# A change to a kernel

A Trainium2 kernel in Tile. Each change is traced through the code before it is run; then its result is given, and at the end why.

## The inputs

From the reference program:

~~~python
kernel_name = 'mk_cond_seq_d4_seqx_r2_1ec00c'
~~~

The reference program's inputs, by name, type and shape:

~~~text
x: float32 [8, 512, 512]
condB_dt: float32 [8]
itok_B_34_63: int32 [8]
fside_Bx16xSxS_0: float32 [8, 16, 512, 512]
itok_B_0_7: int32 [8]
condB_safetyscore: float32 [8]
mask_Bx1xSxS_bk0: bool [8, 1, 512, 512]
L0_cond_A_grid: float32 [2, 512, 512]
L0_cond_B_grid: float32 [3, 512, 512]
L1_cond_W_ada: float32 [512, 1024]
L1_cond_b_ada: float32 [1024]
L1_cond_Wq: float32 [512, 512]
L1_cond_bq: float32 [512]
L1_cond_Wk: float32 [512, 512]
L1_cond_bk: float32 [512]
L1_cond_Wv: float32 [512, 512]
L1_cond_bv: float32 [512]
L1_cond_Wo: float32 [512, 512]
L1_cond_bo: float32 [512]
L1_cond_W1: float32 [512, 2048]
L1_cond_b1: float32 [2048]
L1_cond_W2: float32 [2048, 512]
L1_cond_b2: float32 [512]
L1_cond_g2: float32 [512]
L1_cond_beta2: float32 [512]
L2_cond_Wi: float32 [8, 512, 2048]
L2_cond_bi: float32 [8, 2048]
L2_cond_Wo: float32 [8, 2048, 512]
L2_cond_bo: float32 [8, 512]
L2_cond_gamma: float32 [8, 512]
L2_cond_beta: float32 [8, 512]
L3_cond_U: float32 [512, 32]
L3_cond_V: float32 [512, 32]
L3_cond_safety_bias: float32 [512]
L3_cond_gate_w1: float32 [128, 512]
L3_cond_gate_b1: float32 [128]
L3_cond_gate_w2: float32 [1, 128]
L3_cond_gate_b2: float32 [1]
L3_cond_resp_w: float32 [512, 32]
L3_cond_resp_b: float32 [512]
~~~

## The kernel

This version passes the check below. Parts that the changes do not touch are left out, as marked.

~~~python
import math
from contextlib import ExitStack
import numpy as np
import concourse.bass as bass
import concourse.tile as tile
from concourse import mybir
from concourse.masks import make_identity
from concourse._compat import with_exitstack
F32 = mybir.dt.float32
BF16 = mybir.dt.bfloat16
I32 = mybir.dt.int32
U8 = mybir.dt.uint8
# ... lines 13 to 16 left out
NB = 8
S = 512
D = 512
P = 128
# ... lines 21 to 24 left out
NJ = FF // P
# ... lines 26 to 33 left out
def fused_kernel(ctx: ExitStack, tc: tile.TileContext, a: dict):
    nc = tc.nc
    const = ctx.enter_context(tc.tile_pool(name="const", bufs=1))
    small = ctx.enter_context(tc.tile_pool(name="small", bufs=4))
    xp = ctx.enter_context(tc.tile_pool(name="xp", bufs=1))
# ... lines 39 to 49 left out
        return xp.tile([P, R, D], F32, name=f"x{b}", tag=f"x{b % 4}", bufs=1)
    xt = {0: x_home(0)}
    wo8 = ctx.enter_context(tc.tile_pool(name="w8", bufs=1))
# ... lines 53 to 73 left out
        xp.tile([P, KC, D], F32, name=f"wada{h}", tag=f"x{2 + h}", bufs=1) for h in range(2)
# ... lines 75 to 135 left out
    dram = ctx.enter_context(tc.tile_pool(name="x1_dram", bufs=1, space=bass.MemoryType.DRAM))
# ... lines 137 to 153 left out
    grid = grid_stage(
        tc, a, const, small, dram, xt[0], mhalf, ident, load_wada, load_w, load_rows, embed,
# ... lines 156 to 159 left out
    b1 = const.tile([P, NJ], F32, name="b1")
    def load_late():
        for t, v in ((g2[:, 0, :], "g2"), (g2[:, 1, :], "beta2"), (b1, "b1")):
            tc.keep_in_program_order(nc.sync.dma_start(t, a[v]))
    wl3 = const.tile([P, KC, RK], F32, name="wl3")
    x1d = [dram.tile([P, R, D], F32, name=f"x1d_{b}") for b in range(NB)]
    first = attention_stage(
        tc, a, small, xp, xt, x_home, x1d, grid, ident, sc1, shift, io, wo8, w, (bqk, bvc, bo),
        g2, mhalf, load_w, load_late,
    )
    mlp_stage(tc, a, small, xp, io, wo8, x1d, ident, eidx, sigs, layernorm, rstd_of, phalf, wl3, g2, b1, first)
def w8(pool, name):
    return pool.tile([P, KC, D], F32, name=name, tag="w8", bufs=4)
# ... lines 173 to 179 left out
):
# ... lines 181 to 188 left out
    with ExitStack() as ctx:
        cp = ctx.enter_context(tc.tile_pool(name="coef", bufs=1))
        gp = ctx.enter_context(tc.tile_pool(name="edge", bufs=1))
# ... lines 192 to 204 left out
        N = n * len(blocks)
# ... lines 206 to 212 left out
        with tc.tile_pool(name="raw", bufs=1) as rp:
            a0, b0, a1, b1 = (
                rp.tile([P, R, D], F32, name=k) for k in ("a0", "b0", "a1", "b1")
# ... lines 216 to 230 left out
            halves = slice(0, 2), slice(2, 4)
            for h in halves:
                rows_in(b1, a["B"][1], h)
                rows_in(a1, a["A"][1], h)
# ... lines 235 to 258 left out
            for h in halves:
                tt(ca[:, h, :], b1[:, h, :], a1[:, h, :], ALU.add)
                tt(cb[:, h, :], b1[:, h, :], a1[:, h, :], ALU.subtract)
            tt(cc, b0, b1, ALU.add)
# ... lines 263 to 317 left out
        ):
            coefs[m] = dram.tile([S + 2 * o, D], F32, name=f"coef_{m}")
            pin(
                nc.gpsimd.dma_start(
                    coefs[m][o : o + S, :].rearrange("(p r) j -> p r j", r=R), w
# ... lines 323 to 326 left out
            if m in "qg":
                pin(nc.gpsimd.dma_start(coefs[m][S + 1 : S + 2, :], w[P - 1 : P, R - 1, :]))
# ... lines 329 to 378 left out
        pp = gp.tile([N, 3, W], F32, name="pp")
        tt(pp, ec[:, 0:3, C], fe[:, 0:3, C], ALU.mult)
        stt(pp, te, -0.5, pp, ALU.mult, ALU.add)
# ... lines 382 to 384 left out
        stt(se, pp[:, 0, :], 3.0, pp[:, 2, :], ALU.mult, ALU.add)
        stt(se, pp[:, 1, :], -4.0, se, ALU.mult, ALU.add)
# ... lines 387 to 449 left out
    return dict(coefs=coefs, gab=gab, gte=gte, dth=dth, xed=xed)
def attention_stage(
    tc, a, small, xp, xt, x_home, x1d, grid, ident, sc1, shift, io, wo8, w, rows,
    g2, mhalf, load_w, load_late,
):
    nc = tc.nc
    with ExitStack() as ctx:
        wp = ctx.enter_context(tc.tile_pool(name="aw", bufs=1, reuse_waits="tile"))
        pp = ctx.enter_context(tc.tile_pool(name="ap", bufs=2, reuse_waits="tile"))
        ps = ctx.enter_context(tc.tile_pool(name="a_ps", bufs=1, space=PSUM, reuse_waits="tile"))
# ... lines 460 to 472 left out
        def mask_in(b, r):
            mu = pp.tile([P, S], U8, name=f"mu_{b}_{r}", tag="mu", bufs=2)
            pin(nc.sync.dma_start(mu, a["mask"][b, 0].rearrange("(p r) k -> r p k", r=R)[r]))
            mask[b, r] = mu
        def mask_out(b, r):
            m = pp.tile([P, S], BF16, name=f"mk_{b}_{r}", tag=f"mk{r}", bufs=1)
# ... lines 479 to 483 left out
        def x1_in(b, c):
            tag, bufs = ("tr", 2) if b or c < 2 else (f"s{c}", 1)
            tr = ps.tile([P, R, P], F32, name=f"xtr_{b}_{c}", tag=tag, bufs=bufs)
            for r in range(R):
                tp(tr[:, r, :], xt[b][:, r, c * P : (c + 1) * P])
            t = io.tile([P, S], F32, name=f"x1_{b}_{c}", tag="x1", bufs=4)
# ... lines 490 to 496 left out
        def x1_back(b, r):
# ... lines 498 to 500 left out
            pin(
                nc.vector.tensor_tensor(
                    xt[b][:, r, :], tr.rearrange("p c f -> p (c f)"), bo, ALU.add
# ... lines 504 to 510 left out
        def q_block(b, c, tag="m"):
            pr = ps.tile([P, S], F32, name=f"pq_{b}_{c}", tag=tag)
            half = block(
                pr, lambda k: w["Wq"][:, k, c * P : (c + 1) * P], lambda k: x1s[b, k]
            )
            yield half(0)
            yield half(1)
            t = pp.tile([P, S], F32, name=f"qt_{b}_{c}", tag="qt")
            pin(
                nc.vector.tensor_scalar(
                    t.rearrange("f (r p) -> f r p", r=R), pr.rearrange("f (p r) -> f r p", r=R),
                    bqk[:, 0, c : c + 1], QSCALE, ALU.add, ALU.mult,
                )
            )
            qs[b, c] = t
        def k_block(b, c, tag="m", turn=None):
            pr = ps.tile([P, S], F32, name=f"pk_{b}_{c}", tag=tag)
            for k in range(KC):
                mm(
                    pr, w["Wk"][:, k, c * P : (c + 1) * P], x1s[b, k], k == 0, k == KC - 1
                )
                if k == 1 or k == (2 if turn else 3):
                    yield
                if turn and k == 2:
                    turn(0)
                    turn(1)
            t = pp.tile([P, S], F32, name=f"kt_{b}_{c}", tag="kt")
            pin(nc.scalar.activation(t, pr, AF.Identity, bias=bqk[:, 1, c : c + 1]))
            ks[b, c] = t
            if turn:
                turn(2)
                turn(3)
        def v_block(b, m, tag="m", bufs=1):
# ... lines 544 to 549 left out
            yield half(0)
            yield half(1)
# ... lines 552 to 554 left out
        def o_block(b, r, tag="m"):
            o = ps.tile([P, D], F32, name=f"o_{b}_{r}", tag=tag)
            half = block(
                o, lambda k: cts[b, k][:, r * P : (r + 1) * P], lambda k: w["Wo"][:, k, :]
            )
            yield half(0)
            yield half(1)
            pin(nc.vector.tensor_tensor(xt[b][:, r, :], o, xt[b][:, r, :], ALU.add))
# ... lines 563 to 567 left out
        def coef(n, key, p):
            if key == "e":
                t = xt[n][:, 2 * p : 2 * p + 2, :]
            else:
                tag, bufs = ("gq", 2) if key == "q" else ("gc", 3)
                t = pp.tile([P, 2, D], F32, name=f"g{key}_{n}_{p}", tag=tag, bufs=bufs)
            rows, o = grid["coefs"][key], 2 * p
            if key == "g":
                rows = rows[2 : S + 2, :]
            elif key == "q" and p == 2:
                rows, o = rows[2 : S + 2, :], 2
            else:
                rows = rows[0:S, :]
            pin(nc.sync.dma_start(t, rows.rearrange("(p r) j -> p r j", r=R)[:, o : o + 2, :]))
            gs[n, key, p] = t
        def grid_f(n):
            f = pp.tile([P, R + 2, D], F32, name=f"gf_{n}", tag="gf", bufs=1)
# ... lines 585 to 592 left out
        def grid_loads(n, j):
            if j == -2:
                xt[n] = x_home(n)
                grid_f(n)
            for k, key, p in (
# ... lines 598 to 600 left out
            ):
                if j == k:
                    coef(n, key, p)
        def grid_gate(i):
            t = gs.pop("last", None)
            if t is not None:
                g = small.tile([P, 1], F32, name=f"gate_{i}", tag="gate", bufs=2)
                pin(nc.gpsimd.tensor_tensor(g, t, t, ALU.add))
        def grid_ghosts(n):
            f = gs[n, "f"]
            m1 = small.tile([P, R, 2, 4], F32, name=f"m1_{n}", tag="gm1", bufs=1)
            m2 = small.tile([P, R + 2, 2, 3], F32, name=f"m2_{n}", tag="gm2", bufs=1)
            def times(out, x, y):
                pin(nc.vector.tensor_tensor(out, x, y, ALU.mult))
            for i in range(2):
                o = 508 * i
                times(m1[:, :, i, :], grid["gab"][:, :, i, :], f[:, 1 : R + 1, o : o + 4])
                o = 509 * i
                times(m2[:, :, i, :], grid["gte"][:, :, i, :], f[:, :, o : o + 3])
            e1 = small.tile([P, R, 2], F32, name=f"e1_{n}", tag="ge1", bufs=2)
            e2 = small.tile([P, R + 2, 2], F32, name=f"e2_{n}", tag="ge2", bufs=1)
            pin(nc.vector.tensor_reduce(e1, m1, AX.X, ALU.add))
            pin(nc.vector.tensor_reduce(e2, m2, AX.X, ALU.add))
            gv(e1, e1, e2[:, 2 : R + 2, :], ALU.add)
            gv(e1, e1, e2[:, 0:R, :], ALU.subtract)
            gs[n, "ghost"] = e1
        def grid_op(n, op):
            key, p = op[0], int(op[1])
            f = gs[n, "f"]
            rows = slice(2 * p, 2 * p + 2)
            e = xt[n][:, rows, :] if p < 2 else None
            if key == "q":
                t = gs[n, "q", p]
                gv(t, t, f[:, rows, :], ALU.mult)
            elif key in "egcab":
                o = 2 * p + dict(e=0, g=2).get(key, 1)
                t = gs[n, key, p]
                gv(t, t, f[:, o : o + 2, :], ALU.mult)
            elif key == "w":
                t = gs[n, "q", p]
                gv(t, gs[n, "q", p + 1], t, ALU.subtract)
            elif key in "CG":
                gv(e, e, gs.pop((n, key.lower(), p)), ALU.add)
            elif key == "+":
                gv(e[:, :, L], e[:, :, L], gs[n, "q", p][:, :, M], ALU.add)
            elif key == "-":
                gv(e[:, :, M], e[:, :, M], gs.pop((n, "q", p))[:, :, L], ALU.subtract)
            elif key == "A":
                gv(e[:, :, M], e[:, :, M], gs.pop((n, "a", p))[:, :, L], ALU.add)
            elif key == "B":
                gv(e[:, :, L], e[:, :, L], gs.pop((n, "b", p))[:, :, M], ALU.add)
            elif key == "x":
                ends = e[:, :, 0 : D : D - 1]
                gv(ends, ends, gs[n, "ghost"][:, rows, :], ALU.add)
                pin(
                    nc.vector.scalar_tensor_tensor(
                        e, e, grid["dth"][:, n : n + 1], f[:, 2 * p + 1 : 2 * p + 3, :],
                        ALU.mult, ALU.add,
                    )
                )
                gs["last"] = e[:, 0, 0:1]
                pin(nc.scalar.activation(e, e, AF.Relu))
                x, k = ((xt[n][0:1, 0, :], n), (xt[n][P - 1 : P, R - 1, :], NB + n))[p]
                pin(nc.scalar.dma_start(x, grid["xed"][k : k + 1, :]))
            elif key == "s":
                st = small.tile([P, 2, 6], F32, name=f"gst_{n}_{p}", tag="gst", bufs=2)
                mv = small.tile([P, 2, 2], F32, name=f"gmv_{n}_{p}", tag="gmv", bufs=2)
                rs = small.tile([P, 2], F32, name=f"grs_{n}_{p}", tag="grs", bufs=2)
                for r in range(2):
                    pin(nc.vector.bn_stats(st[:, r, :], e[:, r, :]))
                    pin(nc.vector.bn_aggr(mv[:, r, :], st[:, r, :]))
                gs[n, "st"] = mv, rs
            elif key == "n":
                mv, rs = gs[n, "st"]
                sh = small.tile([P, 2], F32, name=f"gsh_{n}_{p}", tag="gsh", bufs=2)
                pin(
                    nc.vector.scalar_tensor_tensor(sh, mv[:, :, 0], -1.0, rs, ALU.mult, ALU.mult)
                )
                for r in range(2):
                    pin(
                        nc.scalar.activation(
                            e[:, r, :], e[:, r, :], AF.Identity, bias=sh[:, r : r + 1],
                            scale=rs[:, r : r + 1],
                        )
                    )
# ... lines 686 to 692 stand in the diff
            if "|" in ops and not (late and early):
                ops = ops.split("|")[late]
            elif not late:
                ops = ""
            for op in ops.replace("|", "").split():
                if op == "hh":
                    grid_ghosts(n)
                else:
                    grid_op(n, op)
        def grid_pow(n, j):
            if j in (12, 15):
                mv, rs = gs[n, "st"]
                pin(nc.gpsimd.tensor_scalar(rs, mv[:, :, 1], LN_EPS, None, ALU.add))
                pin(nc.gpsimd.tensor_tensor(rs, rs, mhalf[:, 0:2], ALU.pow))
        def grid_step(i, f):
            for n in range(1, NB):
                j = i - (16 * (n - 1) - 8)
                if -2 <= j <= 16:
                    f(n, j)
        head, h0, hT0, wi0 = {}, {}, {}, {}
        def head_load(t):
# ... lines 714 to 721 stand in the diff
            st = small.tile([P, R, 6], F32, name="h0_st", tag="h0_st", bufs=1)
            mv = small.tile([P, R, 2], F32, name="h0_mv", tag="h0_mv", bufs=1)
            for r in range(R):
                pin(nc.vector.bn_stats(st[:, r, :], head["x"][:, r, :]))
                pin(nc.vector.bn_aggr(mv[:, r, :], st[:, r, :]))
            rs = small.tile([P, R], F32, name="h0_r", tag="h0_r", bufs=1)
            pin(nc.gpsimd.tensor_scalar(rs, mv[:, :, 1], LN_EPS, None, ALU.add))
            pin(nc.gpsimd.tensor_tensor(rs, rs, mhalf, ALU.pow))
            sh = small.tile([P, R], F32, name="h0_s", tag="h0_s", bufs=1)
            pin(nc.gpsimd.tensor_tensor(sh, mv[:, :, 0], rs, ALU.mult))
            pin(nc.gpsimd.tensor_scalar(sh, sh, -1.0, None, ALU.mult))
            head["rs"], head["sh"] = rs, sh
        def head_norm(r):
            rs = head["rs"]
            h0[r] = io.tile([P, D], F32, name=f"h0_{r}", tag=f"v{r}", bufs=2)
            pin(
                nc.scalar.activation(
                    h0[r], head["x"][:, r, :], AF.Identity, bias=head["sh"][:, r : r + 1],
                    scale=rs[:, r : r + 1],
                )
            )
        def head_turn(c):
            hT0[c] = io.tile([P, S], F32, name=f"hT0_{c}", tag="x1", bufs=4)
            tr = ps.tile([P, R, P], F32, name=f"h0tr_{c}", tag="m")
            for r in range(R):
                tp(tr[:, r, :], h0[r][:, c * P : (c + 1) * P])
            pin(
                nc.vector.tensor_scalar(
                    hT0[c], tr.rearrange("f r p -> f (r p)"), g2[:, 0, c : c + 1],
                    g2[:, 1, c : c + 1], ALU.mult, ALU.add,
                )
            )
# ... lines 754 to 759 stand in the diff
            if b == 0:
                if t == 0:
                    homes = (("m", 1), ("tr", 2), ("tr", 2), ("ctx", 1))
                    for m in range(4):
                        jobs.append(v_block(0, m, *homes[m]))
                        jobs.append(grid_early(j) for j in (m + 3,))
                    jobs.append(grid_early(7) for _ in range(1))
                    jobs.append(mask_out(0, r) for r in (2, 3))
                elif t == 2:
                    jobs.append(add_bv() for _ in range(1))
# ... lines 770 to 781 stand in the diff
                turn = (lambda c: x1_in(n, c)) if t == 9 else None
                jobs.append(k_block(b, t // 4 + 1, turn=turn))
            elif t in (2, 3, 6, 7):
                if b:
                    jobs.append(o_block(b - 1, (2, 3, 6, 7).index(t)))
            elif t == 11:
                jobs.append(q_block(n, 0))
            elif t == 13:
                jobs.append(k_block(n, 0))
            else:
                jobs.append(v_block(n, (10, 12, 14, 15).index(t)))
            if n < NB:
                if t in (11, 12, 13, 14):
                    jobs.append(x1_back(n, t - 11) for _ in range(1))
                if t >= 12:
                    jobs.append(load_mask(n, t - 12) for _ in range(1))
            elif t == 8:
                jobs.append(head_stats() for _ in range(1))
            elif t in (10, 11):
                jobs.append(head_norm(r) for r in (2 * t - 20, 2 * t - 19))
            elif t >= 12:
                jobs.append(head_turn(t - 12) for _ in range(1))
            for j in jobs:
                yield from j
        bias, ss, sums = {}, {}, {}
        pts, ctxs = {}, {}
        def load_bias(b, c, r):
            for u in range(2):
                hp = 2 * c + u
                bt = pp.tile([P, 2, S], F32, name=f"bt_{b}_{r}_{hp}", tag="bt", bufs=8)
                pin(
                    nc.sync.dma_start(
                        bt,
                        a["bias"][b, 2 * hp : 2 * hp + 2].rearrange("h (p r) k -> r p h k", r=R)[r],
                    )
                )
                bias[b, c, r, u] = bt
        def add_mask(b, c, r):
            for u in range(2):
                bt = bias[b, c, r, u]
                pin(
                    nc.gpsimd.tensor_tensor(
                        bt, bt, mask[b, r][:, None, :].to_broadcast([P, 2, S]), ALU.add
                    )
                )
        def scores(b, c, r):
            for i in range(4):
                s = ps.tile([P, S], F32, name=f"s_{b}_{c}_{r}_{i}", tag=f"s{i}")
                o = i * HD
                mm(
                    s, qs[b, c][o : o + HD, r * P : (r + 1) * P], ks[b, c][o : o + HD, :],
                    True, True,
                )
                ss[i] = s
            sums[b, c, r] = pp.tile([P, 4], F32, name=f"sums_{b}_{c}_{r}", tag="sums", bufs=8)
        def softmax(b, c, r, u):
            bt = bias[b, c, r, u]
            for i in range(2):
                h = 2 * u + i
                mn = small.tile([P, 1], F32, name=f"mn_{b}_{c}_{r}_{h}", tag=f"mn{h}")
                pin(
                    nc.vector.tensor_tensor_reduce(
                        bt[:, i, :], ss[h], bt[:, i, :], -1.0, 3.0e38, ALU.add, ALU.min, mn
                    )
                )
                pin(
                    nc.scalar.activation(
                        bt[:, i, :], bt[:, i, :], AF.Exp, bias=mn, scale=-1.0,
                        accum_out=sums[b, c, r][:, h : h + 1],
                    )
                )
        def turned(b, c, r, u):
            bt = bias.pop((b, c, r, u))
            for i in range(2):
                h = 2 * u + i
                if r % 2 == 0:
                    pts[b, c, r // 2, h] = pp.tile(
                        [P, KC, 2, P], F32, name=f"pt_{b}_{c}_{r}_{h}", tag=f"pt{h}", bufs=1
                    )
                pt = pts[b, c, r // 2, h]
                tr = ps.tile([P, KC, P], F32, name=f"tr_{b}_{c}_{r}_{h}", tag="tr", bufs=2)
# ... lines 863 to 869 stand in the diff
        def values(b, c, g):
            if g == 0:
                ctxs[b, c] = ps.tile([P, R, P], F32, name=f"ctx_{b}_{c}", tag="ctx")
            cx = ctxs[b, c]
            p4 = [pts.pop((b, c, g, i)) for i in range(4)]
            for k in range(KC):
                for i in range(4):
                    h = 4 * c + i
                    mm(
                        cx[i * HD : (i + 1) * HD, 2 * g : 2 * g + 2, :],
                        vs[b, k][:, h * HD : (h + 1) * HD], p4[i][:, k, :, :],
                        k == 0, k == KC - 1,
                    )
        def inverse(b, c, r):
            rs = small.tile([P, 4], F32, name=f"rs_{b}_{c}_{r}", tag="rs")
            pin(nc.vector.reciprocal(rs, sums.pop((b, c, r))))
            rw = pp.tile([P, 4, HD], F32, name=f"rw_{b}_{c}_{r}", tag="rw", bufs=4)
            pin(nc.scalar.copy(rw, rs[:, :, None].to_broadcast([P, 4, HD])))
            sums["w", b, c, r] = rw
        def divide(b, c):
            rb = ps.tile([P, R, P], F32, name=f"rb_{b}_{c}", tag="tr", bufs=2)
            for r in range(R):
# ... lines 892 to 898 stand in the diff
                )
            )
            cts[b, c] = ct
        def drain(jobs):
            for _ in jobs:
                pass
        units = [(b, c, r) for b in range(NB) for c in range(KC) for r in range(R)]
        n = len(units)
        mask_in(0, 0)
        grid_loads(1, -2)
        load_bias(*units[0])
        load_w("Wv")
        grid_loads(1, -1)
        mask_in(0, 1)
        load_bias(*units[1])
        load_w("Wo")
        for c in range(KC):
            x1_in(0, c)
        grid_early(0)
        mask_out(0, 0)
        pin(nc.scalar.copy(bvr, bvc[:, :, None].to_broadcast([P, KC, P])))
        add_mask(*units[0])
        drain(q_block(0, 0))
        grid_early(1)
        drain(k_block(0, 0, "ctx"))
        mask_out(0, 1)
        load_bias(*units[2])
        mask_in(0, 2)
        mask_in(0, 3)
        load_late()
        grid_early(2)
        scores(*units[0])
        for i in range(n + 2):
            now = units[i] if i < n else None
            old = units[i - 1] if 1 <= i <= n else None
            two = units[i - 2] if i >= 2 else None
            jobs = fill(now[0], 4 * now[1] + now[2]) if now else iter(())
            grid_gate(i)
            if i + 1 < n:
                add_mask(*units[i + 1])
            grid_step(i - 1, grid_pow)
            pair = two and two[2] % 2 == 1
            if pair:
                values(two[0], two[1], two[2] // 2)
            for u in range(2):
                if old:
                    turned(*old, u)
                if now:
                    softmax(*now, u)
                next(jobs, None)
            drain(jobs)
            split = pair and two[2] == R - 1
            if split:
                grid_step(i, lambda n, j: grid_sums(n, j, late=False))
                divide(two[0], two[1])
            if old:
# ... lines 955 to 964 stand in the diff
                scores(*units[i + 1])
        for r in range(R):
            drain(o_block(NB - 1, r, ("m", "s0", "s1", "s2")[r]))
        nc.sync.dma_start(x1d[NB - 1], xt[NB - 1])
        head_load(16)
        return wi0, head["x"], hT0
def mlp_stage(tc, a, small, xp, io, wo8, x1d, ident, eidx, sigs, layernorm, rstd_of, phalf, wl3, g2, b1, first):
    nc = tc.nc
    H = 256
    NG = 4
    pin = tc.keep_in_program_order
    with ExitStack() as ctx:
        wp = ctx.enter_context(tc.tile_pool(name="fw", bufs=1, reuse_waits="tile"))
        ap = ctx.enter_context(tc.tile_pool(name="fa", bufs=2, reuse_waits="tile"))
        ps = ctx.enter_context(tc.tile_pool(name="f_ps", bufs=2, space=PSUM, reuse_waits="tile"))
        dp = ctx.enter_context(tc.tile_pool(name="x2_dram", bufs=1, space=bass.MemoryType.DRAM))
        x2d = [dp.tile([P, R, D], F32, name=f"x2d_{b}") for b in range(NB)]
        def mm(out, lhsT, rhs, start, stop):
            pin(nc.tensor.matmul(out, lhsT=lhsT, rhs=rhs, start=start, stop=stop))
        def tp(out, src, idn=ident):
            pin(nc.tensor.transpose(out, src, idn))
        def add(out, x, y, op=ALU.add):
            pin(nc.vector.tensor_tensor(out, x, y, op))
        def gadd(out, x, y, op=ALU.add):
            pin(nc.gpsimd.tensor_tensor(out, x, y, op))
        def quad(t, i, j):
            return t[:, 2 * i : 2 * i + 2, H * j : H * j + H]
        n = 2 * RK
        sb = ap.tile([P, D], F32, name="sb", tag="gamma")
        qm = ap.tile([n, D], F32, name="qm", tag="gamma")
        below = wp.tile([n, RK], F32, name="below")
        qbs = {}
        def square(src, other, tag):
            junk = ap.tile([n, D], F32, name=f"junk_{tag}", tag="tmp", bufs=4)
            s = small.tile([n, 1], F32, name=f"{tag}_s", tag=f"{tag}_s")
            pin(nc.vector.tensor_tensor_reduce(junk, src, other, 1.0, 0.0, ALU.mult, ALU.add, s))
            return s
        def inverse_norm(n2):
            d = small.tile([n, 1], F32, name="gs_d", tag="gs_d")
            pin(nc.gpsimd.tensor_tensor(d, n2, phalf[:n], ALU.pow))
            pin(nc.vector.tensor_scalar(d, d, GS_EPS, None, ALU.add))
            r = small.tile([n, 1], F32, name="gs_r", tag="gs_r")
            pin(nc.vector.reciprocal(r, d))
            return r
        def gs_a(i):
            qb = ap.tile([n, D], F32, name=f"qb_{i}", tag="beta", bufs=2)
            for o in (0, RK):
                pin(
                    nc.gpsimd.dma_start(
                        qb[o : o + RK, :], qm[o + i : o + i + 1, None, :].to_broadcast([1, RK, D])
                    )
                )
            qbs[i] = qb
        def gs_b(i):
            qb = qbs.pop(i)
            n2 = square(qb, qb, "gn")
            dot = square(qm, qb, "gd")
            r = inverse_norm(n2)
            al = small.tile([n, 1], F32, name=f"al_{i}", tag="gs_al")
            pin(nc.vector.tensor_scalar(al, dot, r, r, ALU.mult, ALU.mult))
            pin(nc.vector.tensor_tensor(al, al, below[:, i : i + 1], ALU.mult))
            pin(nc.vector.scalar_tensor_tensor(qm, qb, al, qm, ALU.mult, ALU.add))
            if i + 1 < RK:
                gs_a(i + 1)
        lr = {}
        def low_rank(part):
            if part == 0:
                r = inverse_norm(square(qm, qm, "gn"))
                pin(nc.vector.tensor_scalar(qm, qm, r, None, ALU.mult))
            elif part == 1:
                tr = ps.tile([P, KC, n], F32, name="qtr", tag="tr")
                for c in range(KC):
                    tp(tr[:, c, :], qm[:, c * P : (c + 1) * P], ident[:n, :n])
                lr["qd"] = ap.tile([P, KC, n], F32, name="qd", tag="beta", bufs=2)
                pin(nc.vector.tensor_copy(lr["qd"], tr))
            elif part == 2:
                qd = lr["qd"]
                pg = ps.tile([RK, RK], F32, name="pg", tag="tr")
                for c in range(KC):
                    mm(pg, qd[:, c, RK:n], qd[:, c, RK:n], c == 0, c == KC - 1)
                lr["g"] = small.tile([RK, RK], F32, name="gram", tag="gram", bufs=1)
                pin(nc.vector.tensor_copy(lr["g"], pg))
            elif part == 3:
# ... lines 1048 to 1121 left out
        def load_extra(q):
# ... lines 1123 to 1126 left out
            for n_, bufs in (("bo_e", 1), ("gamma", 2), ("beta", 2)):
                t = ap.tile([P, D], F32, name=f"{n_}_{q}", tag=n_, bufs=bufs)
                nc.sync.dma_start(t, a[n_][one, :].to_broadcast([P, D]))
                rows.append(t)
# ... lines 1131 to 1136 left out
        def load_x(q):
            xs[q] = w8(wo8, f"x_{q}")
            nc.sync.dma_start(xs[q], x1d[q] if q < NB else x2d[q - NB])
# ... lines 1140 to 1163 left out
        def turn(q, c):
            t = io.tile([P, S], F32, name=f"bt_{q}_{c}", tag="x1", bufs=4)
# ... lines 1166 to 1202 left out
        def w_quads(q, g, f, hold=False):
            w = wis[q][g]
            A = {(i, j): quad(w, j, i) for i in range(2) for j in range(2)}
            s1, s2, s4 = (
                ap.tile([P, 2, H], F32, name=f"ws{i}_{q}_{g}", tag="ws", bufs=6) for i in (1, 2, 4)
            )
            f(s1, A[1, 0], A[1, 1])
            f(s2, s1, A[0, 0], ALU.subtract)
# ... lines 1211 to 1215 left out
            wss[q, g] = {
                "A00": A[0, 0], "A01": A[0, 1], "A11": A[1, 1], "S3": A[1, 0],
                "S1": s1, "S2": s2, "S4": s4,
# ... lines 1219 to 1222 left out
        def run(q, hooks):
            def go(s):
                for f in hooks.get(s, []):
                    f()
            func = AF.Gelu_apprx_sigmoid if q < NB else AF.Gelu
            bi = b1 if q < NB else extra[q][0]
# ... lines 1229 to 1236 left out
            for g in range(NG):
# ... lines 1238 to 1251 left out
                for m, (an, bn) in enumerate(L1):
# ... lines 1253 to 1261 left out
                    p.append(u)
# ... lines 1263 to 1265 left out
                    elif m == 1:
                        add(out[0, 0], p[1], u1)
                    elif m == 2:
# ... lines 1269 to 1272 left out
                    elif m == 3:
                        u3 = ap.tile([P, 2, H], F32, name=f"u3_{q}_{g}", tag="tmp", bufs=4)
                        add(u3, p[3], u2)
                    elif m == 4:
                        add(out[1, 1], p[4], u3)
                        add(u2, p[4], u2)
                    elif m == 5:
                        add(out[1, 0], p[5], u3)
                        gelu(1)
                    elif m == 6:
# ... lines 1283 to 1339 left out
        def tail_norm(q, rows):
            if q not in outs:
                outs[q] = dict(
# ... lines 1343 to 1354 left out
        def tail_turn(q, rows, cs):
            cols = extra[q][2]
            t = outs[q]
            if cs[0] == 0:
                t["sum"] = small.tile([P, KC], F32, name=f"pool_{q}_{rows[0]}", tag="pool")
                t["pooled"].append(t["sum"])
# ... lines 1361 to 1385 left out
        def gate(q):
# ... lines 1387 to 1393 left out
            pin(nc.vector.tensor_scalar(h1, pg, 1.0 / S, gb1, ALU.mult, ALU.add))
# ... lines 1395 to 1428 left out
        def at(hooks, s, f, *args):
            hooks.setdefault(s, []).append(lambda: f(*args))
# ... lines 1431 to 1436 left out
        for q in range(NQ):
            hooks = {}
            nx = q + 1 if q + 1 < NQ else None
            at(hooks, 0, load_wo, q)
            if nx:
                if nx >= NB:
                    at(hooks, 45, load_extra, nx)
                at(hooks, 2, load_x, nx)
                for g in range(NG):
                    at(hooks, 7 * (g + 1), load_wi, nx, g)
            if 1 <= q <= NB:
                at(hooks, 4, lambda q=q: nc.sync.dma_start(x2d[q - 1], xs[q - 1]))
            at(hooks, 2 if q else 26, add_row, q)
            at(hooks, 7, w_quads, q, 2, gadd)
            at(hooks, 14, w_quads, q, 3, gadd)
            for g in range(NG):
                at(hooks, 18 + 2 * g, t13, q, g)
            if nx:
                if nx < NB:
                    at(hooks, 33, norm, nx)
                for c in range(KC):
                    at(hooks, 41 + 2 * c, turn, nx, c)
                at(hooks, 50, b_quads, nx)
                at(hooks, 46, w_quads, nx, 0, gadd)
                at(hooks, 50, w_quads, nx, 1, gadd)
            if q < NB:
                for i, s in enumerate((4, 18, 30, 53) if q else (18, 24, 30, 53)):
                    at(hooks, s, gs_b, 4 * q + i)
            if q == 0:
                at(hooks, 8, gs_a, 0)
                at(hooks, 10, load_constants)
                at(hooks, 38, constants)
            if q == NB:
                for i, s in enumerate((5, 11, 14, 16, 20)):
                    at(hooks, s, low_rank, i)
            elif q > NB:
                every = range(R)
                o = q - 1
                at(hooks, 8, tail_norm, o, every)
                for c in range(KC):
                    at(hooks, 29 + 2 * c, tail_turn, o, every, [c])
                at(hooks, 37, tail_gamma, o, every)
                at(hooks, 38, tail_feats, o, every)
                at(hooks, 39, gate, o)
                at(hooks, 41, strength, o)
                at(hooks, 42, add_beta, o)
                for r in range(R):
                    at(hooks, 45, tail_sum, o, r)
                    at(hooks, (47, 48, 49, 51)[r], tail_add, o, r)
            if q == NQ - 1:
                half = range(0, 2)
                at(hooks, 49, tail_norm, q, half)
                for c in range(KC):
                    at(hooks, 51 + c, tail_turn, q, half, [c])
                at(hooks, 55, tail_feats, q, half)
                at(hooks, 55, tail_gamma, q, half)
# ... lines 1493 to 1513 left out
        pin(nc.vector.tensor_scalar(h1, pg, 1.0 / S, gb1, ALU.mult, ALU.add))
# ... lines 1515 to 1540 left out
def lay_out(i):
# ... lines 1542 to 1545 left out
    for A_, B_ in ((A, B), (A[:, ::-1], B[:, ::-1])):
        sides.append(np.concatenate([A_[0, :3], B_[0, :4], B_[2, :3], A_[1, :1], B_[1, :1]]))
    arrays = {
# ... lines 1549 to 1557 left out
        "edge_f": np.concatenate([x[:, :4], x[:, : S - 5 : -1]]),
# ... lines 1559 to 1563 left out
        "b1": columns(i["L1_cond_b1"]),
# ... lines 1565 to 1586 left out
def kernel(**inputs):
# ... lines 1588 to 1595 left out
    aps["out"] = nc.dram_tensor("out_0", (NB, S, D), F32, kind="ExternalOutput").ap()
# ... lines 1597 to 1600 left out
~~~

## The check

Each version is built for the chip and then run in the instruction-level simulator with its race detector on. The run must end, and the outputs must be finite and agree with the reference within bounds. A version can fail by a data race, a semaphore race, a deadlock, NaN or inf, wrong values, a read of memory that it has not written, or a refusal by the build. The simulator fills memory that was never written with NaN and refuses most reads of bytes that still belong to an earlier tile. Tile gives a tile its slot at its first write; tiles of one tag take their slots in the order in which the code first writes them, while other ready work may be reordered; a deadlock over slots is found when the kernel is built.

## Change 1, to the kernel above

~~~diff
--- before.py
+++ after.py
@@ -686,7 +686,7 @@
         GRID = {
             0: "q0 q1", 1: "e0 | w0", 2: "c0 hh C0", 3: "+0", 4: "-0 g0", 5: "G0 |", 6: "a0 A0",
             7: "b0 B0", 8: "x0 q2", 9: "e1 | w1 c1", 10: "C1 +1", 11: "-1 g1", 12: "G1 s0",
-            13: "a1 | n0 A1 b1", 14: "B1 x1", 15: "s1", 16: "n1",
+            13: "a1 | A1 b1", 14: "B1 x1", 15: "n0 s1", 16: "n1",
         }
         def grid_sums(n, j, late=True, early=True):
             ops = GRID.get(j, "")
@@ -714,8 +714,8 @@
             if t == 1:
                 head["x"] = w8(wo8, "x_0")
                 nc.sync.dma_start(head["x"], x1d[0])
-            if t in (3, 5, 11, 16):
-                g = (3, 5, 11, 16).index(t)
+            if t in (3, 5, 15, 16):
+                g = (3, 5, 15, 16).index(t)
                 wi0[g] = xp.tile([P, KC, D], F32, name=f"w1_{g}", tag=f"x{g}", bufs=1)
                 load_w1(nc, wi0[g], a, g)
         def head_stats():
@@ -754,6 +754,16 @@
         def grid_early(j):
             grid_sums(1, j)
             grid_loads(1, j)
+        def halves(b):
+            for g in (
+                q_block(b, 1), k_block(b, 1), q_block(b, 2), k_block(b, 2), o_block(b - 1, 0),
+                q_block(b, 3), k_block(b, 3), *(o_block(b - 1, r) for r in (1, 2, 3)),
+            ):
+                next(g)
+                yield
+                for _ in g:
+                    pass
+                yield
         def fill(b, t):
             n = b + 1
             jobs = []
@@ -770,12 +780,11 @@
                 elif t in (3, 4, 6, 7):
                     jobs.append(x1_back(0, (3, 4, 6, 7).index(t)) for _ in range(1))
             if n == NB:
-                at = dict(q=(0, 4, 9), k=(1, 6, 10), o=(2, 3, 7, 8))
-                for key, f in (("q", q_block), ("k", k_block)):
-                    if t in at[key]:
-                        jobs.append(f(b, at[key].index(t) + 1))
-                if t in at["o"]:
-                    jobs.append(o_block(b - 1, at["o"].index(t)))
+                if t == 0:
+                    head["fill"] = halves(b)
+                jobs.append(
+                    next(head["fill"], None) for _ in range(2 if t in (0, 7, 8, 11) else 1)
+                )
             elif t in (0, 4, 8):
                 jobs.append(q_block(b, t // 4 + 1))
             elif t in (1, 5, 9):
@@ -863,7 +872,12 @@
                 for k in range(KC):
                     tp(tr[:, k, :], bt[:, i, k * P : (k + 1) * P])
                 t = 4 * c + r
-                if i == 0 and not (u == 0 and (t in (1, 3, 4, 5, 7, 9, 15) or (b == 0 and t < 8))):
+                scalar = i == 1 or (
+                    u == 0 and (t in (1, 3, 4, 5, 7, 9, 15) or (b == 0 and t < 8))
+                )
+                if b == NB - 1:
+                    scalar = i == 1 and u == 0
+                if not scalar:
                     pin(nc.vector.tensor_copy(pt[:, :, r % 2, :], tr))
                 else:
                     pin(nc.scalar.copy(pt[:, :, r % 2, :], tr))
@@ -892,7 +906,8 @@
                 tp(rb[:, r, :], sums.pop(("w", b, c, r)).rearrange("p h d -> p (h d)"))
             rbs = pp.tile([P, S], F32, name=f"rbs_{b}_{c}", tag="rbs", bufs=1)
             pin(nc.scalar.copy(rbs, rb.rearrange("f r p -> f (r p)")))
-            ct = pp.tile([P, S], F32, name=f"ct_{b}_{c}", tag="ct", bufs=5)
+            tag, bufs = (("gq", 2), ("gc", 3))[c // 2] if b == NB - 1 else ("ct", 5)
+            ct = pp.tile([P, S], F32, name=f"ct_{b}_{c}", tag=tag, bufs=bufs)
             pin(
                 nc.vector.tensor_tensor(
                     ct, ctxs.pop((b, c)).rearrange("f r p -> f (r p)"), rbs, ALU.mult
@@ -955,10 +970,10 @@
                 inverse(*old)
             if i + 3 < n:
                 load_bias(*units[i + 3])
+            if now and now[0] and now[1:] == ((2, 1) if now[0] < NB - 1 else (3, 3)):
+                nc.sync.dma_start(x1d[now[0] - 1], xt[now[0] - 1])
             if now and now[0] == NB - 1:
                 head_load(4 * now[1] + now[2])
-            if now and now[0] and now[1:] == (2, 1):
-                nc.sync.dma_start(x1d[now[0] - 1], xt[now[0] - 1])
             grid_step(i, lambda n, j: grid_sums(n, j, early=not split))
             grid_step(i, grid_loads)
             if i + 1 < n:
~~~

### Trace

1. The hunks, in order.
   - GRID: `n0` moves from j=13 to the front of j=15, before `s1`. Tags gst, gmv, grs, gsh; tile xt[n].
   - `head_load`: the third trip moves from t=11 to t=15. Tile w1_2, tag x2.
   - New generator `halves(b)`: ten block generators, each cut in two steps. PSUM tag "m".
   - `fill`: for the last batch (n == NB, b = 7) one or two steps of `halves` per unit replace whole blocks.
   - `turned`: chooses Vector or Scalar for the PSUM copy of `tr`.
   - `divide`: ct of batch 7 goes to tags gq and gc.
   - Main loop: the x1d[6] store moves to unit (3,3) and now precedes `head_load`.

2. Does `n0` at j=15 still find its statistics? `s0` at j=12 sets `gs[n, "st"] = mv, rs`. `grid_step(i - 1, grid_pow)` runs with j=12 one unit later and makes rs. At j=15 the ops run left to right, so `mv, rs = gs[n, "st"]` reads the p=0 pair before `s1` replaces it. The pow for j=15 then handles p=1, and `n1` at j=16 reads that. gst, gmv and grs each have two slots for two live tiles. For n the value j=15 falls at t=7 of batch n-1, and `x1_in(n, c)` starts at t=9, so rows 0:2 are normalised before they are transposed. At t=5 (j=13) the unit is split: the early call runs `a1`, the late call `A1 b1`. This closes.

3. Is xt[6] safe from the w1_2 load? xt[6] has tag x2, and w1_2 has the same tag with bufs=1. At t=15 the new order is `nc.sync.dma_start(x1d[now[0] - 1], xt[now[0] - 1])`, then `head_load(15)`. The store reads xt[6] before the next x2 tile is written, and w1_2 must take its slot after that. Tags x0 and x1 at t=3 and t=5 belonged to xt[4] and xt[5], which were stored in earlier batches. What remains is whether the last `o_block(6, r)` comes before the store, which step 4 counts.

4. Count the steps of `halves(7)`. Ten items with two yields each give 20 steps. `range(2 if t in (0, 7, 8, 11) else 1)` gives 16 + 4 = 20. The order is q1, k1, q2, k2, o0, q3, k3, o1, o2, o3. Running totals:
   - t=0: 2, q1 done
   - t=1: 3; t=2: 4, k1 done
   - t=3: 5; t=4: 6, q2 done
   - t=5: 7; t=6: 8, k2 done
   - t=7: 10, o0 done
   - t=8: 12, q3 done
   - t=9: 13; t=10: 14, k3 done
   - t=11: 16, o1 done
   - t=12: 17, o2 opened
   - t=13: 18, o2 done
   - t=14: 19, o3 opened
   - t=15: 20, o3 done

   scores for c=1, 2, 3 are issued at the ends of t=3, 7 and 11, after their q and k. qt has two slots: q2 is written at t=4 after the scores of c=0 ended at t=2, and q3 at t=8 after those of c=1 ended at t=6. The last o_block ends inside t=15, before the store, so step 3 closes too.

5. The new thing is a block held open from one unit to the next. In the old code every job of `fill` was drained inside its unit by `drain(jobs)`, so the "m" bank was free again by the end of the unit. Now `next(g)` in `halves` runs `yield half(0)` and the tile `o = ps.tile([P, D], F32, ..., tag=tag)` with tag "m" stays unfinished. The pool is `name="a_ps", bufs=1`, and these calls pass no bufs, so "m" has one slot. Does anything else take "m" while a block is open?

6. Candidates in batch 7: `values` uses "ctx", `divide` and `turned` use "tr", `scores` uses s0 to s3. `head_turn` has `tr = ps.tile([P, R, P], F32, name=f"h0tr_{c}", tag="m")`, also without bufs. It is queued for `t >= 12` as `head_turn(t - 12)`, after the `halves` step in the same `fill`. For t=1, 3, 5 and 9 a block is also open, but no other "m" tile is written, so those units close.

7. At t=12 the trip is: step 17 calls `next(g)` on o_block(6, 2), which writes tile o_6_2 in "m" with half 0. The generator expression ends. `head_turn(0)` follows and does `tp(tr[:, r, :], h0[r]...)` into h0tr_0, the next tile of tag "m". Its first write needs the slot of o_6_2. That slot is released only after all accesses to o_6_2, including half(1) and `nc.vector.tensor_tensor(xt[b][:, r, :], o, xt[b][:, r, :], ALU.add)`. Those are step 18, at t=13, later in the code.

8. Could the scheduler move half(1) ahead of the transposes? The attention stage's `mm`, `tp` and `block` are in left-out lines. The pattern visible elsewhere is `pin(nc.tensor.matmul(...))` and `pin(nc.tensor.transpose(...))` in `mlp_stage`, with pin as `tc.keep_in_program_order`; the attention stage pins every printed direct compute call. With pinned TensorE work, the transpose of h0tr_0 must precede half(1) of o_6_2, while h0tr_0 waits for a slot that only half(1) and its add can free. That is a cycle, and no later instruction breaks it. The same shape repeats at t=14 with o_6_3 and `head_turn(2)`.

9. The remaining hunks. `turned`: Vector and Scalar may both read PSUM and write SBUF, as the Trainium skill page on PSUM states, and the old condition is kept for b < 7 by negation. `divide`: batch 7 takes two gq slots for c=0, 1 and two of three gc slots for c=2, 3; the grid's last user is n=7, finished at t=8 of batch 6, and [P,S] fits in [P,2,D]. The five ct slots still hold batch 6's four tiles until t=15, which is why the move is needed. Neither adds a fault.

10. Weighing: the grid move, the x2 load order and the ct tags close on their printed lines. The one-slot tag "m" is requested by `head_turn(0)` while o_6_2 is half done, so a slot cycle is expected when the kernel is built, before any value is computed. The only reservation is that the pin on the attention stage's matmuls and transposes is out of sight. The forecast is a deadlock.

Verdict before the run: it deadlocks (chance of passing: 6 in 100).

### Result

The version deadlocked.

~~~text
DeadlockException: Deadlock detected!
Tile w1_2_11447 (needed by I-11448, InstDMACopy from kernel.py::174) is waiting for a slot of tag 'x2' of pool 'xp' (bufs=1); all of that tag's slots are held by x6_6704.
Tile w1_3_11527 (needed by I-11528, InstDMACopy from kernel.py::174) is waiting for a slot of tag 'x3' of pool 'xp' (bufs=1); all of that tag's slots are held by x7_8097.
Tile wi_1_0_11656 (needed by I-11657, InstDMACopy from kernel.py::174) is waiting for a slot of tag 'x0' of pool 'xp' (bufs=1); all of that tag's slots are held by w1_0_10545.
Tile wi_1_1_11732 (needed by I-11733, InstDMACopy from kernel.py::174) is waiting for a slot of tag 'x1' of pool 'xp' (bufs=1); all of that tag's slots are held by w1_1_10693.
Tile x_3_12753 (needed by I-12754, InstDMACopy from kernel.py::1154) is waiting for a slot of tag 'w8' of pool 'w8' (bufs=4); all of that tag's slots are held by Wo_489, x_0_10405, x_1_11616, x_2_12194.
Tile h0tr_0_11201 (needed by I-11202, InstMatmult from kernel.py::464) is waiting for a slot of tag 'm' of pool 'a_ps' (bufs=1); all of that tag's slots are held by o_6_2_11179.
If the tiles on a line above must be live at the same time, raise bufs= for their tag or give some of them another tag.
  line 1612, in kernel: with tile.TileContext(nc) as tc:
~~~

## Trying a fix

Steps 7 and 8 found it: `h0tr_0` (I-11202) wants the only slot of `m`, held by the half-done `o_6_2`. At t=14 `o_6_3` would repeat it against `head_turn(2)`. The x0 to x3 and `w8` waits likely follow from that stalled point.

~~~diff
--- before.py
+++ after.py
@@ -810,5 +810,5 @@
                 jobs.append(head_norm(r) for r in (2 * t - 20, 2 * t - 19))
             elif t >= 12:
-                jobs.append(head_turn(t - 12) for _ in range(1))
+                jobs.insert(t % 2, (head_turn(t - 12) for _ in range(1)))
             for j in jobs:
                 yield from j
~~~

At t=12 and 14 the turn goes first, after o1 and o2 have closed; at t=13 and 15 it still follows the step that closes o2 and o3. Thus `m` never holds an open block when `h0tr` asks for it. The 20 steps stay, k3 ends x1's last use at t=10, and `head_norm` ends at t=11. The remaining risk is a fault hidden behind the deadlock, in the moved grid step or the new ct tags. Chance of passing: 88 in 100.

The patched version passed the check.

The run confirms that turning before the opening step at t=12 and t=14 removes the deadlock; no second fault shows, and the patched version was not run on a chip. The patch cures the fault and keeps all 20 steps of `halves`. The first halves of o2 and o3 still run at t=12 and t=14, but each now follows the turn of its unit. That the remaining waits followed from this one was inferred, and their absence agrees.

## Why change 1 failed

The rule, from the code and the message: where an engine's work is kept in program order, its work on a one-slot tile must be finished before the code has it write the next tile of its tag. Before the change, `drain(jobs)` kept it by running each block whole within its unit, so every turn found "m" free. The `mm` and `tp` lines are left out, so their pinning is likely, not printed.

On a chip. The build stops while the instructions are being ordered, so no program exists and nothing reaches a chip.

The trace in hindsight. Steps 5 to 7 decided it, and the recount of step 4 holds. Step 5 is loose for `k_block`, whose first yield follows its matmuls for k=0 and 1 and is no `half(0)`; the block is open all the same.

Step 8 rested on left-out lines, the attention stage's `mm`, `tp` and `block`; the message supports that reading, and so does the pass of the patched version, which changes only where the turns stand. The repeat at t=14 is sound on paper but not in the message. The x2 wait in the message does not upset step 3: the x1d[6] store waits for the blocked `o_block` work.

To carry over. When a change splits a generator that holds a one-slot tile across loop trips, and its work is kept in program order, count the steps at each trip and check that no other tile of that tag is written while a block is open.
